# A change to a kernel

A Trainium2 kernel in raw Bass. Each change is traced through the code before it is run; then its result is given, and at the end why.

## The inputs

From the reference program:

~~~python
kernel_name = 'mk_hybrid_d2_jaxref_r8_12bae8'
~~~

The reference program's inputs, by name, type and shape:

~~~text
L0_attn_a_x: float32 [2, 512, 512]
L0_attn_a_w_q: float32 [512, 512]
L0_attn_a_w_k: float32 [512, 512]
L0_attn_a_w_v: float32 [512, 512]
L0_attn_a_w_o: float32 [512, 512]
L0_attn_b_W_in: float32 [2048, 512]
L0_attn_b_conv_w: float32 [1024, 4]
L0_attn_b_conv_b: float32 [1024]
L0_attn_b_W_x: float32 [64, 1024]
L0_attn_b_W_dt: float32 [1024, 32]
L0_attn_b_b_dt: float32 [1024]
L0_attn_b_A_log: float32 [1024, 16]
L0_attn_b_D: float32 [1024]
L0_attn_b_W_out: float32 [512, 1024]
L0_ffn_w_gate: float32 [1376, 512]
L0_ffn_b_gate: float32 [1376]
L0_ffn_w_up: float32 [1376, 512]
L0_ffn_b_up: float32 [1376]
L0_ffn_w_down: float32 [512, 1376]
L0_ffn_b_down: float32 [512]
L1_attn_a_wq: float32 [4096, 512]
L1_attn_a_wk: float32 [1024, 512]
L1_attn_a_wv: float32 [1024, 512]
L1_attn_a_wo: float32 [512, 4096]
L1_attn_b_w_gate: float32 [1376, 512]
L1_attn_b_w_up: float32 [1376, 512]
L1_attn_b_w_down: float32 [512, 1376]
L1_ffn_route_w: float32 [8, 512]
L1_ffn_A: float32 [8, 16, 512]
L1_ffn_Bw: float32 [8, 512, 16]
~~~

## The kernel

This version passes the check below. Parts that the changes do not touch are left out, as marked.

~~~python
from contextlib import ExitStack
import numpy as np
import concourse.bass as bass
from concourse import mybir
F32 = mybir.dt.float32
F32R = mybir.dt.float32r
I32 = mybir.dt.int32
BF16 = mybir.dt.bfloat16
ALU = mybir.AluOpType
ACT = mybir.ActivationFunctionType
AX = mybir.AxisListType
P = 128
B, L, H = 2, 512, 512
TT, HC = L // P, H // P
INTER = 1376
FK = -(-INTER // P)
# ... lines 17 to 19 left out
G_KV, G_REP, G_HD = 8, 4, 128
GH = G_KV * G_REP
SYS, IMG = 35, 107
E, R_LORA = 8, 16
EW = E * R_LORA + E
A_QUADS = A_HEADS // 4
# ... lines 26 to 32 stand in the diff
LN_EPS, RMS_EPS = 1e-5, 1e-6
RING, RING_IN = 8, 4
HL = L // 2
QS = 8
NG = 4
SEG = HL + 1
G_RING = 3
def unit_names():
    names = [("aq", m) for m in range(HC)] + [("ak", m) for m in range(HC)]
    names += [("av", c) for c in range(HC)] + [("ao", c) for c in range(HC)]
    names += [(w, k) for k in range(FK) for w in ("fg", "fu", "fd")]
    names += [(w, i) for i in range(DT) for w in ("mx", "mg", "mo")]
    names += [("gv", i) for i in range(2 * HC)] + [("gk", g) for g in range(G_KV)]
    names += [(w, h) for h in range(G_KV * G_REP) for w in ("gq", "go")]
    names += [(w, j, c) for j in range(len(TK_W)) for w in ("tg", "tu") for c in range(HC)]
    names += [("td", k) for k in range(FK)]
    return names
UNIT_AT = {n: i for i, n in enumerate(unit_names())}
def schedule():
    s = []
    def ffn(b):
        s = []
        for k in range(FK + 1):
            s += [("fproj", b, k), ("fmul", b, k)] if k < FK else []
# ... lines 57 to 64 left out
    def mix(a, c):
        out, done = [], 0
        for n, item in enumerate(a):
            out.append(item)
            want = (n + 1) * len(c) // len(a)
            out += c[done:want]
            done = want
        return out
    s += [("ln", 0), ("attn_qkv", 0), ("ln", 1), ("attn_heads", 0), ("attn_out", 0)]
    s += [("attn_qkv", 1), ("ln", 0), ("attn_heads", 1), ("attn_out", 1)]
    s += ffn(0)[:1] + [("ln", 1)] + ffn(0)[1:]
    s += ffn(1)[:1] + [("ln", 0)] + ffn(1)[1:2] + front(0) + mix(scan(0), ffn(1)[2:])
    s += back(0)[:1] + [("ln", 1)] + back(0)[1:]
    s += front(1) + [("ln", 0)] + mix(scan(1), ffn(0))
    s += back(1)[:1] + [("ln", 0)] + back(1)[1:]
# ... lines 80 to 86 stand in the diff
    if kind == "attn_qkv":
        return [("aq", m) for m in range(HC)] + [("ak", m) for m in range(HC)] + [("av", c) for c in range(HC)]
    if kind == "attn_out":
        return [("ao", c) for c in range(HC)]
    if kind == "fproj":
        return [("fg", item[2]), ("fu", item[2])]
    if kind == "fdown":
        return [("fd", item[2])]
    if kind == "mproj":
        return [("mx", i) for i in range(DT)]
    if kind == "mback":
        i = item[2]
        return ([("mg", i)] if i < DT else []) + ([("mo", i - 1)] if i else [])
    if kind == "gqa":
        out = [("gv", i) for i in range(2 * HC)] + [("gk", 0), ("gq", 0), ("gq", 1)]
        for h in range(GH):
            if h + 2 < GH:
                out.append(("gq", h + 2))
            if (h + 3) % G_REP == 0 and h + 3 < GH:
                out.append(("gk", (h + 3) // G_REP))
            if h % G_REP == 0 and h:
# ... lines 108 to 114 stand in the diff
def columns(widths):
    at, out = 0, {}
    for name, w in widths:
# ... lines 118 to 124 stand in the diff
unit_hi unit_split unit_used consts_ready eps_set negA_exp dve_step act_step x_added
ln_stat ln_sqrt ln_rows ln_turned ln_hi ln_lo
a_proj a_hi a_lo a_stack_out_0 a_stack_out_1 a_stack_in_0 a_stack_in_1 a_stack_in_2 a_v a_v_kept a_ones a_kept_ones
a_scores a_max a_max_split a_max_turned a_max_rows a_max_in_0 a_max_in_1 a_ones_in a_scores_T a_exp a_values a_quad_kept a_quad_turned a_normed o_turned o_hi o_lo a_out
f_gate f_up f_gated f_mul f_split f_acc
m_proj m_pad_zero m_pad m_conv m_silu m_ssm m_ssm_kept m_rms_in m_rms_sqrt m_rows m_turned m_rows_kept m_bc_out m_bc_in_0 m_bc_in_1
m_dt_pre m_dt_exp m_dt_ln m_dt_clip m_dt_sub m_dtx m_dA m_u m_h m_hc m_y m_y_kept
# ... lines 132 to 141 stand in the diff
        if it[0] == "fdown" and it[2] == FK - 1 or it[0] == "mback" and it[2] == DT:
            n = TT
        total += n
        done[it[1]] = total if n else done.get(it[1], 0)
    return done
def hybrid_layers(nc, x_d, units_d, const_d, small_d, bdown_d, out_d):
    items = schedule()
    order = [u for it in items for u in item_units(it)]
    down_units = [u for u, name in enumerate(order) if name[0] in ("fd", "mo", "td")]
    row_done = added_by_row(items)
    first_unit, n = [], 0
    for it in items:
        first_unit.append(n)
        n += len(item_units(it))
    with ExitStack() as ctx:
        def sb(name, shape, dt=F32):
            return ctx.enter_context(nc.sbuf_tensor(name, shape, dt))
        s = {n: ctx.enter_context(nc.semaphore(n)) for n in SEMS}
        unit_in = [s["unit_in_0"], s["unit_in_1"], s["unit_in_2"], s["unit_in_3"]]
        stack_in = [s["a_stack_in_0"], s["a_stack_in_1"], s["a_stack_in_2"]]
# ... lines 162 to 171 stand in the diff
        ra_lo = sb("ra_lo", [P, HC * EW], F32R)
        negA = sb("negA", [P, DT * N_ST])
        eps = sb("eps", [P, 2])
        x = sb("x_sb", [P, B, TT, H])
        hT_hi = sb("hT_hi", [P, B, HC, L], F32R)
        hT_lo = sb("hT_lo", [P, B, HC, L], F32R)
        w_in = sb("w_in", [P, RING_IN, 512])
        w_hi = sb("w_hi", [P, RING, 512], F32R)
        w_lo = sb("w_lo", [P, RING, 512], F32R)
# ... lines 181 to 188 stand in the diff
        areas["stages"] = (nc.sbuf_base + 4 * TT * H, ARENA)
        cuts = {}
# ... lines 191 to 197 stand in the diff
        xn = cut("n", TT * H, TT)
        a_v = cut("a", TT * A_HEADS * A_VW, TT)
        a_q, a_k = cut("a", 3 * 1024, 6, F32R), cut("a", 3 * 1024, 6, F32R)
        a_hi, a_lo = a_q[:, 4:6], a_k[:, 4:6]
        a_o = cut("a", TT * H, TT)
# ... lines 203 to 206 left out
        a_quad = cut("a", L)
        cuts["a_out"] = cuts["a"]
        a_pT = cut("a", 8 * L, 8)
        a_oT_hi, a_oT_lo = cut("a_out", HC * L, HC, F32R), cut("a_out", HC * L, HC, F32R)
        m_xs = cut("m", DT * L, DT)
        cuts["m_front"] = cuts["m"]
        m_bc = cut("m", 2 * N_ST * HL, 2 * N_ST)
        m_e, m_l, m_dt = cut("m_rows", 2 * HL, 2), cut("m_rows", 2 * HL, 2), cut("m_rows", 4 * HL, 4)
# ... lines 215 to 224 left out
        g_kc, g_qc = f_s[:, :], f_g[:, :]
        g_k0_hi, g_k0_lo = cut("g", 2 * P, 2, F32R), cut("g", 2 * P, 2, F32R)
        g_k_hi, g_k_lo = f_hi, f_lo
# ... lines 228 to 230 left out
        g_p = [g_pr[:, t * (t + 1) // 2 * P:(t + 1) * (t + 2) // 2 * P] for t in range(TT)]
        g_bank = [(0, 0), (0, P), (1, 0), (2, 0)]
        g_out_bank = [6, 3, 7, 3]
# ... lines 234 to 247 stand in the diff
        l_eq, l_rank, l_hot = cut("l", TT * E, TT), cut("l", TT * E, TT), cut("l", TT * E, TT)
        l_max, l_first = cut("l", TT), cut("l", TT)
        ps = ctx.enter_context(nc.psum_tensor("ps", [P, 8, 512], F32))
        def col(name, lo=0, hi=None):
            a, b = (CONST if name in CONST else SMALL)[name]
            t = const if name in CONST else small
            return t[:, a + lo:(a + hi if hi is not None else b)]
        def across(ap, n):
            return ap.unsqueeze(ap.ndim).broadcast_to(list(ap.shape) + [n])
        ident = col("ident")
        stack_d = nc.dram_tensor("stack_scratch", (B, 2, 3, A_HEADS, A_DK, L), F32, kind="Internal").ap()
        bc_d = nc.dram_tensor("bc_scratch", (B, 2 * N_ST, L), F32, kind="Internal").ap()
        def counting(eng, step=None):
            made, seen, uses = {}, {}, {}
            def did(ins, sem=None):
                sem = step if sem is None else sem
                ins.then_inc(sem, 1)
                made[sem.name] = made.get(sem.name, 0) + 1
                eng.wait_ge(sem, made[sem.name])
            def go(ins, sem=None):
                sem = step if sem is None else sem
                ins.then_inc(sem, 1)
                made[sem.name] = made.get(sem.name, 0) + 1
            def own(sem, back):
                if made.get(sem.name, 0) > back:
                    eng.wait_ge(sem, made[sem.name] - back)
            def need(sem, k=1):
                seen[sem.name] = seen.get(sem.name, 0) + k
                eng.wait_ge(sem, seen[sem.name])
            def reuse(name, sem, depth=1, step=1):
                uses[name] = uses.get(name, 0) + 1
                if uses[name] > depth:
                    eng.wait_ge(sem, step * (uses[name] - depth))
            def f_reuse():
# ... lines 282 to 289 left out
        def _(sp):
            c = counting(sp)
            sp.dma_start(x[:, 0], x_d[0].rearrange("(t p) h -> p t h", p=P)).then_inc(x_in[0], 16)
            sp.dma_start(const[:, :], const_d).then_inc(s["const_in"], 16)
# ... lines 294 to 307 left out
            sp.dma_start(small[:, :], small_d).then_inc(s["small_in"], 16)
            sp.dma_start(bdown[:, :], bdown_d.partition_broadcast(P)).then_inc(s["bdown_in"], 16)
            for n, it in enumerate(items):
                nxt = first_unit[n] + len(item_units(it))
                b = it[1]
                if it[0] == "attn_qkv":
                    load_units(first_unit[n] + 2 * HC)
                    for qk in range(2):
                        for m in range(HC):
                            if qk:
                                load_units(first_unit[n] + 2 * HC + m + 1)
                            for part, sem, src in ((0, s["a_hi"], a_hi), (1, s["a_lo"], a_lo)):
                                c["need"](sem)
# ... lines 321 to 324 left out
                elif it[0] == "attn_heads":
# ... lines 326 to 337 left out
                    for row in (A_ROWS, 64 + A_ROWS):
                        sp.dma_start(a_k[row:row + 2].bitcast(F32), a_quad[0:2].unsqueeze(1).broadcast_to([2, 6, L])).then_inc(s["a_ones_in"], 16)
# ... lines 340 to 355 left out
                elif it[0] == "scan" and it[2:] in ((0, DT - 1, 1), (1, 0, 0)):
                    load_units(first_unit[n] + RING_IN)
                    left = it[4] * QS // NG
                    sp.wait_ge(s["m_u"], (2 * b + 1) * DT * N_ST // NG - left)
                    sp.wait_ge(s["m_hc"], (2 * b + 1) * DT * N_ST // NG - left)
                    load_bc(b, 1, 1 - it[4])
# ... lines 362 to 364 left out
            for b in range(B):
                sp.wait_ge(s["x_added"], row_done[b])
                sp.dma_start(out_d[b].rearrange("(t p) h -> p t h", p=P), x[:, b]).then_inc(s["x_out"], 16)
            sp.wait_ge(s["x_out"], 16 * B)
        @block.gpsimd
        def _(pool):
# ... lines 371 to 374 left out
            def split_units(upto):
                while at["u"] < min(upto, len(order)):
                    u = at["u"]
                    raw, r = w_in[:, u % RING_IN], u % RING
                    pool.wait_ge(unit_in[u % RING_IN], 16 * (u // RING_IN + 1))
                    if u >= RING:
                        pool.wait_ge(s["unit_used"], u - RING + 1)
                    c["did"](nc.gpsimd.tensor_scalar(w_hi[:, r], raw, 1.0, 1.0, ALU.mult, ALU.mult), s["unit_hi"])
                    c["did"](nc.gpsimd.tensor_tensor(w_lo[:, r], raw, w_hi[:, r].bitcast(F32), ALU.subtract), s["unit_split"])
# ... lines 384 to 394 stand in the diff
                        if name[0] not in ("gk", "gq"):
                            continue
                        split_units(first_unit[n] + min(k + RING - 1, len(names)))
                        need(s["g_swap"], 2)
                        sw = g_sw[:, ropes["all"] % 2]
                        c["did"](nc.gpsimd.tensor_tensor(sw, sw, col("sin"), ALU.mult), s["g_rot"])
                        ropes["all"] += 1
                        if name[0] == "gq":
                            need(s["g_q_high"])
                            r = ropes["q"] % 2
                            c["did"](nc.gpsimd.tensor_tensor(g_q_lo[:, r], g_qk[:, r], g_q_hi[:, r].bitcast(F32), ALU.subtract), s["g_q_split"])
                            ropes["q"] += 1
                    split_units(first_unit[n] + len(names))
                else:
                    split_units(first_unit[n] + len(item_units(it)))
        @block.tensor
        def _(pe):
# ... lines 412 to 416 left out
            def claim(bank, sem):
                if bank in drained:
                    pe.wait_ge(*drained[bank])
                drains[sem.name] = drains.get(sem.name, 0) + 1
                drained[bank] = (sem, drains[sem.name])
                return ps[:, bank]
            def mm(out, lhsT, rhs, start, stop, sem=None):
                ins = T.matmul(out, lhsT, rhs, start=start, stop=stop)
                if sem is not None:
                    ins.then_inc(sem, 1)
# ... lines 427 to 429 left out
            def mm3(out, lhi, llo, rhi, rlo, start, stop, sem=None):
                mm(out, llo, rhi, start, False)
                mm(out, lhi, rlo, False, False)
                mm(out, lhi, rhi, False, stop, sem)
            def turn(out, in_, sem=None):
                ins = T.transpose(out, in_, ident)
                if sem is not None:
                    ins.then_inc(sem, 1)
# ... lines 438 to 445 left out
            def project(bank_ap, name, b, sem):
                hi, lo = unit(name)
                for k in range(HC):
                    w = slice(k * P, (k + 1) * P)
                    mm3(bank_ap, hi[:, w], lo[:, w], hT_hi[:, b, k], hT_lo[:, b, k], k == 0, k == HC - 1,
                        sem if k == HC - 1 else None)
                release()
            def rows(bank_ap, names, src_hi, src_lo, t, width, sem):
                for k in range(HC):
                    hi, lo = unit(names[k], k)
                    w = slice(t * P, (t + 1) * P)
                    mm3(bank_ap[:, 0:width], src_hi[:, k, w], src_lo[:, k, w], hi[:, 0:width], lo[:, 0:width],
                        k == 0, k == HC - 1, sem if k == HC - 1 else None)
            def turn_tiles(src, turned, drain):
                for k in range(HC):
                    o = claim(k, drain)
# ... lines 462 to 475 left out
            def attn_heads(b):
                if b == 0:
                    need(s["a_kept_ones"], 2 * TT)
                def maxima(k):
                    j, bank = k // TT - 1, 6 + (k // TT - 1) % 2
# ... lines 481 to 483 left out
                for k in range(TT * A_QUADS + A_LAG + 3):
                    j, r = k // TT, k % TT
                    w = slice(r * P, (r + 1) * P)
                    if j < A_QUADS:
# ... lines 488 to 490 left out
                        for pair in range(2):
                            slot, bank = j % 3 * 2 + pair, pair * 2
# ... lines 493 to 528 left out
            def attn_out(b):
# ... lines 530 to 535 left out
            def down(name, k, last, split, acc, kp=P):
                need(split)
                hi, lo = unit(name)
                for t in range(TT):
                    if k == 0:
                        claim(t, s["x_added"])
                    w = slice(t * P, (t + 1) * P)
                    mm3(ps[:, t], f_hi[0:kp, k % 2, w], f_lo[0:kp, k % 2, w], hi[0:kp], lo[0:kp], k == 0, k == last,
                        acc if k == last else None)
                release()
# ... lines 546 to 593 left out
            def gqa(b):
# ... lines 595 to 598 left out
                def claim_rope(bank):
                    o = claim(bank, s["g_swap"])
                    drains["g_swap"] += 1
                    drained[bank] = (s["g_swap"], drains["g_swap"])
# ... lines 603 to 607 left out
                def scores(h):
# ... lines 609 to 613 left out
                    for t in range(TT):
                        bank, at_s = g_bank[t]
# ... lines 616 to 639 left out
                def out_rows(g, tiles):
                    if 0 in tiles:
                        need(s["g_lo"], G_REP)
                    for t in tiles:
                        o = claim(g_out_bank[t], s["x_added"])
                        for r in range(G_REP):
                            hi, lo = unit(("go", g * G_REP + r), r)
# ... lines 647 to 668 left out
                out_rows(G_KV - 1, range(TT))
            def lora(b):
                for t in range(TT):
                    o = claim(4 + t // 2, s["l_read"]) if t % 2 == 0 else ps[:, 4 + t // 2]
                    a, w = t % 2 * EW, slice(t * P, (t + 1) * P)
                    for k in range(HC):
                        mm3(o[:, a:a + EW], hT_hi[:, b, k, w], hT_lo[:, b, k, w], ra_hi[:, k * EW:(k + 1) * EW],
                            ra_lo[:, k * EW:(k + 1) * EW], k == 0, k == HC - 1, s["l_h"] if k == HC - 1 and t % 2 else None)
                need(s["l_wh"])
                o = claim(6, s["l_kept"])
                for t in range(TT):
                    turn(o[:, t * P:(t + 1) * P], l_wh[:, t], s["l_turned"] if t == TT - 1 else None)
# ... lines 681 to 701 stand in the diff
            for n, it in enumerate(items):
                if n == 1:
                    pe.wait_ge(s["small_in"], 16)
                    pe.wait_ge(s["consts_ready"], 1)
                if it[0] in stages:
                    stages[it[0]](*it[1:])
# ... lines 708 to 714 stand in the diff
                need(s["ln_stat"])
                did(A(sd[:, :], mv[:, :, 1], ACT.Sqrt, bias=eps[:, 0:1]), s["ln_sqrt"])
                for k in range(HC):
                    need(s["ln_turned"])
                    did(A(hT_hi[:, b, k], ps[:, k], ACT.Copy), s["ln_hi"])
            def attn_qkv(b):
                for m in range(2 * HC):
                    need(s["a_proj"])
                    reuse(f"a_hi{m % 2}", stack_out[m % 2], 1, 3 * 16)
                    did(A(a_hi[:, m % 2], ps[:, 4 + m % 2], ACT.Copy), s["a_hi"])
                for t in range(TT):
                    need(s["a_v"])
                    did(A(a_v[:, t].rearrange("p (h d) -> p h d", h=A_HEADS)[:, :, 0:A_DK], ps[:, t].rearrange("p (h d) -> p h d", h=A_HEADS), ACT.Copy),
                        s["a_v_kept"])
            def attn_heads(b):
                def maxima(k):
                    j, bank = k // TT - 1, 6 + (k // TT - 1) % 2
                    if k % TT == 0 and 0 <= j < A_QUADS:
                        need(s["a_max_turned"])
                        reuse(f"max_in{j % 2}", max_in[j % 2], 1, 2 * 16)
                        go(A(a_max_T[0:32, j % 2], ps[0:32, bank, 0:P], ACT.Copy), s["a_max_rows"])
                for k in range(TT * A_QUADS + A_LAG + 3):
                    kQ = k - A_LAG - 5
                    if kQ >= 0 and kQ % TT == 0:
                        quad = kQ // TT
                        act.wait_ge(s["a_values"], TT * (A_QUADS * b + quad + 1))
                        reuse("a_quad", s["a_quad_turned"])
# ... lines 742 to 752 left out
            def attn_out(b):
# ... lines 754 to 802 left out
            def gqa(b):
# ... lines 804 to 807 left out
                def swap(bank):
# ... lines 809 to 814 left out
                def exp(t):
                    bank, at_s = g_bank[t]
                    if t % 2 == 0:
                        need(s["g_shift"])
                    if heads_done["g"]:
                        act.wait_ge(s["g_turned"], heads_done["g"] * TT)
                    did(A(g_p[t], g_s0 if t == 0 else ps[:, bank, at_s:at_s + (t + 1) * P], ACT.Exp, bias=g_sh[:, t:t + 1],
                          scale=G_HD ** -0.5, accum_out=g_sum[:, t:t + 1]), s["g_exp"])
                def keep_turned(t):
                    act.wait_ge(s["g_turned"], heads_done["g"] * TT + t + 1)
                    if heads_done["g"]:
                        act.wait_ge(s["g_values"], heads_done["g"])
                    did(A(g_pT[:, 0:t + 1, t * P:(t + 1) * P], ps[:, 4 + t % 2, 0:(t + 1) * P].rearrange("p (a c) -> p a c", c=P),
                          ACT.Copy), s["g_pT_act"])
                def keep_values(h):
                    need(s["g_values"])
                    if h % G_REP == 0:
                        reuse("g_a_hi", s["g_out"], 1, TT)
                    did(A(g_a_hi[:, h % G_REP], ps[:, 6], ACT.Copy), s["g_hi"])
                swap(3)
                swap(7)
                swap(7)
                for h in range(GH):
                    exp(0)
                    exp(1)
                    late = h % G_REP == 1 and h > 1
                    if h and not late:
# ... lines 842 to 844 left out
                    if late:
# ... lines 846 to 848 left out
                    if h + 2 < GH:
                        swap(7)
                    if (h + 3) % G_REP == 0 and h + 3 < GH:
                        swap(3)
                    keep_turned(3)
                    heads_done["g"] += 1
                keep_values(GH - 1)
# ... lines 856 to 886 stand in the diff
            for n, it in enumerate(items):
                if n == 1:
                    act.wait_ge(s["small_in"], 16)
                    did(A(negA[:, :], col("A_log"), ACT.Exp), s["negA_exp"])
                    act.wait_ge(s["consts_ready"], 1)
                if it[0] == "fmul" or it[0] == "mback" and it[2] < DT:
                    c["skip_f"]()
                if it[0] in stages:
                    stages[it[0]](*it[1:])
        @block.vector
        def _(dve):
# ... lines 898 to 904 stand in the diff
                did(V.tensor_tensor(lo, src, hi.bitcast(F32), ALU.subtract), sem)
            def add_rows(b, t, bank):
                go(V.tensor_tensor(x[:, b, t], x[:, b, t], ps[:, bank], ALU.add), s["x_added"])
            def ln(b):
                own(s["x_added"], 0)
                for t in range(TT):
                    go(V.bn_stats(stat[:, t], x[:, b, t]))
                own(s["dve_step"], 0)
                for t in range(TT - 1):
                    go(V.bn_aggr(mv[:, t], stat[:, t]))
# ... lines 915 to 917 left out
                for t in range(TT):
                    go(V.tensor_scalar(xn[:, t], x[:, b, t], mv[:, t, 0:1], sd[:, t:t + 1], ALU.subtract, ALU.mult), s["ln_rows"])
                for k in range(HC):
                    need(s["ln_hi"])
                    go(V.tensor_tensor(hT_lo[:, b, k], ps[:, k], hT_hi[:, b, k].bitcast(F32), ALU.subtract), s["ln_lo"])
            def attn_qkv(b):
                if b == 0:
                    heads = a_v.rearrange("p t (h d) -> p t h d", h=A_HEADS)
                    for t in range(TT):
                        go(V.memset(heads[:, t, :, A_DK:A_DK + 1], 1.0), s["a_kept_ones"])
                        go(V.memset(heads[:, t, :, A_DK + 1:A_VW], 0.0), s["a_kept_ones"])
# ... lines 929 to 959 left out
            def attn_out(b):
# ... lines 961 to 966 left out
            def add_accumulators(b, acc):
                for t in range(TT):
                    need(acc)
                    add_rows(b, t, t)
# ... lines 971 to 1008 left out
            def scan(b, half, i, q):
# ... lines 1010 to 1050 left out
                for g in range(q * QS // NG, (q + 1) * QS // NG):
# ... lines 1052 to 1073 left out
                    rows = m_st[:, slot:slot + NG, 1:SEG]
# ... lines 1075 to 1088 left out
            def gqa(b):
                def times_cos(out, bank, sem):
                    need(sem)
                    did(V.tensor_tensor(out, ps[:, bank], col("cos"), ALU.mult), s["g_cos"])
                def rope(out, part):
                    need(s["g_rot"])
                    did(V.tensor_tensor(out, part, g_sw[:, done["swap"] % 2], ALU.add), s["g_roped"])
# ... lines 1096 to 1108 left out
                def top(t, src=None):
                    bank, at_s = g_bank[t]
# ... lines 1111 to 1119 left out
                def keep_turned(t):
                    dve.wait_ge(s["g_turned"], done["g"] * TT + t + 1)
                    if done["g"]:
                        dve.wait_ge(s["g_values"], done["g"])
# ... lines 1124 to 1128 left out
                def add(t):
# ... lines 1130 to 1136 left out
                for h in range(GH):
# ... lines 1138 to 1140 left out
                    did(V.tensor_tensor(g_s0, ps[:, 0, 0:P], col("key_scale"), ALU.mult))
                    did(V.tensor_tensor(g_s0, g_s0, col("mask"), ALU.add))
# ... lines 1143 to 1169 left out
                    done["g"] += 1
                values_low(GH - 1)
                for t in range(TT):
                    add(t)
            def lora(b):
# ... lines 1175 to 1177 left out
                logits, er = l_h[:, :, E * R_LORA:EW], E * R_LORA
                did(V.reduce_max(l_max, logits, AX.X))
                did(V.tensor_tensor(l_eq, logits, across(l_max, E), ALU.is_equal))
                did(V.tensor_tensor(l_rank, l_eq, col("rev").unsqueeze(1).broadcast_to([P, TT, E]), ALU.mult))
                did(V.reduce_max(l_first, l_rank, AX.X))
                did(V.tensor_tensor(l_hot, l_rank, across(l_first, E), ALU.is_equal))
                did(V.tensor_tensor(l_hot, l_hot, across(l_max, E), ALU.mult))
                for t in range(TT):
                    did(V.tensor_tensor(l_wh[:, t].rearrange("p (e r) -> p e r", e=E), l_h[:, t, 0:er].rearrange("p (e r) -> p e r", e=E),
                                        across(l_hot[:, t], R_LORA), ALU.mult), s["l_wh"] if t == TT - 1 else None)
# ... lines 1188 to 1259 stand in the diff
            did(V.memset(eps[:, 1:2], RMS_EPS), s["eps_set"])
            dve.wait_ge(x_in[0], 16)
            for n, it in enumerate(items):
                if n == 1:
# ... lines 1264 to 1267 left out
                    did(V.tensor_copy(ident_r[:, :], ident))
                    did(V.tensor_copy(mask_r[:, :], col("mask")))
                    split(ra_hi[:, :], ra_lo[:, :], col("route_A"), None)
                    dve.wait_ge(s["negA_exp"], 1)
                    did(V.tensor_scalar(negA[:, :], negA[:, :], -1.0, None, ALU.mult), s["consts_ready"])
                if it[0] in stages:
                    stages[it[0]](*it[1:])
def unit_block(name, w):
    def out_tile(m, rows):
        part = np.zeros((P, H), np.float32)
        part[:rows.shape[0]] = rows
# ... lines 1279 to 1283 left out
    kind, k = name[0], name[1]
    r = slice(k * P, (k + 1) * P)
    if kind in ("aq", "ak", "fg", "fu", "mx", "gq", "gk"):
# ... lines 1287 to 1291 left out
    if kind in ("av", "ao", "fd", "mo", "go", "td"):
        src = w[dict(av="L0_attn_a_w_v", ao="L0_attn_a_w_o", fd="L0_ffn_w_down", mo="L0_attn_b_W_out", go="L1_attn_a_wo",
                     td="L1_attn_b_w_down")[kind]]
# ... lines 1295 to 1355 left out
~~~

## The check

Each version is built for the chip and then run in the instruction-level simulator with its race detector on. The run must end, and the outputs must be finite and agree with the reference within bounds. A version can fail by a data race, a semaphore race, a deadlock, NaN or inf, wrong values, a read of memory that it has not written, or a refusal by the build. The simulator fills memory that was never written with NaN and refuses most reads of bytes that still belong to an earlier tile. The race detector takes semaphore waits and drains, with what follows from them, as order. Queue order serves between TensorE's matmuls and transposes, except in the row-tile case below; on another engine it does not order a compute instruction's write after an earlier compute instruction's read, whatever the distance. It also counts as data races, when nothing orders them, two engines on one PSUM bank and 32-partition quadrant, reads included; two matmuls from different row tiles of one tiling mode into one bank and quadrant; and two Pool instructions in which different Q7 cores both read or both write the same 16 partitions, the cores being counted from each operand's start partition. A wait on an engine's compute instruction covers its earlier compute instructions. Most reads of SBUF or PSUM bytes last written under another tensor's name are refused, padding included.

## Change 1, to the kernel above

~~~diff
--- before.py
+++ after.py
@@ -26,7 +26,7 @@
 A_ROWS = 3 * A_DK
 A_LAG = 6
 A_VW = 32
-BITS = 5
+K_BITS = 31
 ARENA = 19300
 TOPK = INTER // 2
 TK_W = [512, 512, INTER - 1024]
@@ -80,7 +80,7 @@
     s += [("ln", 1)] + ffn(1) + [("ln", 1)]
     s += [("gqa", 0), ("gqa", 1)]
     both = [("ln", 0), ("ln", 1)], [("lora", 0), ("lora", 1)]
-    s += both[0] + both[1] + both[0] + [("topk", 0), ("topk", 1)] + both[0] + both[1]
+    s += both[0] + both[1] + both[0] + [("topk", 1)] + both[0] + both[1]
     return s
 def item_units(item):
     kind = item[0]
@@ -108,7 +108,7 @@
                 out += [("go", h - G_REP + r) for r in range(G_REP)]
         return out + [("go", GH - G_REP + r) for r in range(G_REP)]
     if kind == "topk":
-        return [(w, j, c) for j in range(len(TK_W)) for w in ("tg", "tu") for c in range(HC)] + [("td", k) for k in range(FK)]
+        return [(w, j, c) for w in ("tg", "tu") for j in range(len(TK_W)) for c in range(HC)] + B * [("td", k) for k in range(FK)]
     return []
 def scan_group(b, half, i, g):
     return ((2 * b + half) * DT + i) * (N_ST // NG) + g
@@ -118,7 +118,7 @@
         out[name] = (at, at + w)
         at += w
     return out, at
-CONST, CONST_W = columns([("ident", P), ("mask", P), ("key_scale", P), ("cos", L), ("sin", L), ("rev", E)])
+CONST, CONST_W = columns([("ident", P), ("rev", E), ("mask", P), ("key_scale", P), ("cos", L), ("sin", L)])
 SMALL, SMALL_W = columns([("b_gate", FK), ("b_up", FK), ("conv_w", DT * K_CONV), ("conv_b", DT), ("b_dt", DT), ("D", DT),
                           ("A_log", DT * N_ST), ("W_x", DT * 64), ("W_dt", D_IN), ("route_A", HC * (E * R_LORA + E)), ("Bw", H)])
 SEMS = """const_in small_in bdown_in x_in_0 x_in_1 x_out unit_in_0 unit_in_1 unit_in_2 unit_in_3
@@ -132,10 +132,10 @@
 g_v g_v_kept g_k g_q g_swap g_cos g_rot g_roped g_q_high g_k_split g_q_split g_scores g_shift g_exp g_p g_turned g_pT_act g_pT_dve
 g_values g_hi g_lo g_out
 l_h l_read l_wh l_turned l_kept l_out
-k_bits k_cand k_count k_mask k_gate k_up k_silu k_up_kept k_abs k_masked k_turned k_hi k_lo k_acc
+k_bits k_cand_0 k_cand_1 k_less_0 k_less_1 k_count_0 k_count_1 k_thr k_diff k_mask k_gate k_up k_silu k_up_kept k_abs k_masked k_turned k_hi k_lo k_acc
 """.split()
 def added_by_row(items):
-    per = dict(attn_out=TT, gqa=TT * G_KV, lora=TT, topk=TT)
+    per = dict(attn_out=TT, gqa=TT * G_KV, lora=TT, topk=B * TT)
     total, done = 0, {}
     for it in items:
         n = per.get(it[0], 0)
@@ -162,10 +162,12 @@
         x_in = [s["x_in_0"], s["x_in_1"]]
         bc_in = [s["m_bc_in_0"], s["m_bc_in_1"]]
         max_in = [s["a_max_in_0"], s["a_max_in_1"]]
+        cand, less, count = ([s[f"k_{n}_{b}"] for b in range(B)] for n in ("cand", "less", "count"))
         stack_out = [s["a_stack_out_0"], s["a_stack_out_1"]]
-        const = sb("const_sb", [P, CONST_W])
-        small = sb("small_sb", [P, SMALL_W])
-        bdown = sb("bdown", [P, H])
+        tables = sb("tables", [P, CONST_W + SMALL_W])
+        const, small = tables[:, 0:CONST_W], tables[:, CONST_W:]
+        loose = sb("loose", [P, 3 * 512])
+        bdown, f_g, f_s = loose[:, 0:H], loose[:, 512:1024], loose[:, 1024:1536]
         ident_r = sb("ident_r", [P, P], F32R)
         mask_r = sb("mask_r", [P, P], F32R)
         ra_hi = sb("ra_hi", [P, HC * EW], F32R)
@@ -181,8 +183,6 @@
         stat = sb("stat", [P, TT, 6])
         mv = sb("mv", [P, TT, 2])
         sd = sb("sd", [P, TT])
-        f_g = sb("f_g", [P, 512])
-        f_s = sb("f_s", [P, 512])
         f_hi = sb("f_hi", [P, 2, 512], F32R)
         f_lo = sb("f_lo", [P, 2, 512], F32R)
         areas = {"rows": (nc.sbuf_base, TT * H)}
@@ -191,7 +191,7 @@
         def cut(stage, words, parts=1, dt=F32):
             at = cuts.get(stage, 0)
             cuts[stage] = at + words
-            base, size = areas["rows" if stage in ("n", "l", "m_rows") else "stages"]
+            base, size = areas["rows" if stage in ("n", "l", "m_rows", "k_rows") else "stages"]
             assert cuts[stage] <= size, (stage, cuts[stage])
             t = nc.alloc_sbuf_tensor_at(f"{stage}_{at}", [P, words * 4 // mybir.dt.size(dt)], dt, offset=base + 4 * at, align_bytes=4)
             return t[:, :] if parts == 1 else t[:, :].rearrange("p (a c) -> p a c", a=parts)
@@ -234,14 +234,19 @@
         g_pT = cut("g", TT * L, TT)
         g_a_hi, g_a_lo = cut("g", G_REP * L, G_REP, F32R), cut("g", G_REP * L, G_REP, F32R)
         g_max, g_sh, g_sum, g_inv = cut("g", TT), cut("g", TT), cut("g", TT), cut("g", TT)
-        k_s, k_u, k_abs = cut("k", TT * INTER, TT), cut("k", TT * INTER, TT), cut("k", TT * INTER, TT)
-        k_eq = cut("k", INTER)
-        k_junk = cut("k", INTER, 2, BF16)
-        k_sign = k_eq[:, :].bitcast(BF16)
-        k_sum, k_low, k_high = cut("k", 2), cut("k", 2, 1, I32), cut("k", 2, 1, I32)
-        k_cnt, k_drop = cut("k", TT), cut("k", TT)
-        k_t, k_cand, k_ok = cut("k", TT, 1, I32), cut("k", TT, 1, I32), cut("k", TT, 1, I32)
-        k_bit = cut("k", BITS, 1, I32)
+        k_free = CONST["mask"][0]
+        k_tiles = [cut("k", INTER) for _ in range(14)] + [cut("k_rows", INTER), loose[:, 0:INTER]]
+        k_tiles += [tables[:, k_free + n * INTER:k_free + (n + 1) * INTER] for n in range(2)]
+        assert k_free + 2 * INTER + INTER // 2 <= CONST_W + SMALL["Bw"][0]
+        k_s, k_abs = [k_tiles[b * TT:(b + 1) * TT] for b in range(B)], [k_tiles[(B + b) * TT:(B + b + 1) * TT] for b in range(B)]
+        k_eq, k_rank = k_tiles[2 * B * TT:]
+        k_junk = k_eq.bitcast(BF16).rearrange("p (a c) -> p a c", a=2)
+        k_sign = k_rank.bitcast(BF16).rearrange("p (a c) -> p a c", a=2)
+        k_spare = tables[:, k_free + 2 * INTER:k_free + 2 * INTER + INTER // 2].bitcast(BF16)
+        k_cnt, k_diff, k_drop = cut("k_rows", B * TT, B), cut("k_rows", B * TT, B), cut("k_rows", B * TT, B)
+        k_cand, k_no = cut("k_rows", B * TT, B, I32), cut("k_rows", B * TT, B, I32)
+        k_low, k_high, k_up = cut("k_rows", 2, 1, I32), cut("k_rows", 2, 1, I32), cut("k_rows", 2, 1, I32)
+        k_bit = cut("k_rows", K_BITS + 1, 1, I32)
         l_h = cut("l", TT * EW, TT)
         l_wh = cut("l", TT * P, TT)
         l_whT = cut("l", L)
@@ -384,11 +389,15 @@
                     at["u"] += 1
             for n, it in enumerate(items):
                 if it[0] == "topk":
-                    split_units(first_unit[n] + 2 * len(TK_W) * HC)
-                    for t in range(TT):
-                        need(s["k_mask"])
-                        c["did"](nc.gpsimd.tensor_tensor(k_s[:, t], k_u[:, t], k_abs[:, t], ALU.mult), s["k_masked"])
-                    split_units(first_unit[n] + len(item_units(it)))
+                    downs = first_unit[n] + 2 * len(TK_W) * HC
+                    split_units(downs + RING - HC)
+                    for b in range(B):
+                        for t in range(TT):
+                            if b and t == 2:
+                                split_units(downs + FK + 2)
+                            need(s["k_mask"])
+                            c["did"](nc.gpsimd.tensor_tensor(k_s[b][t], k_s[b][t], k_abs[b][t], ALU.mult), s["k_masked"])
+                        split_units(downs + (b + 1) * FK)
                 elif it[0] == "gqa":
                     names = item_units(it)
                     for k, name in enumerate(names):
@@ -681,21 +690,23 @@
                 need(s["l_kept"])
                 for t in range(TT):
                     mm(claim(t, s["x_added"]), l_whT[:, t * P:(t + 1) * P], col("Bw"), True, True, s["l_out"])
-            def topk(b):
-                for j, w in enumerate(TK_W):
-                    for kind, sem, drain, bank in (("tg", s["k_gate"], s["k_silu"], 0), ("tu", s["k_up"], s["k_up_kept"], 4)):
-                        for t in range(TT):
-                            rows(claim(bank + t, drain), [(kind, j, k) for k in range(HC)], hT_hi[:, b], hT_lo[:, b], t, w, sem)
+            def topk(_):
+                for kind, sem, drain in (("tg", s["k_gate"], s["k_silu"]), ("tu", s["k_up"], s["k_up_kept"])):
+                    for j, w in enumerate(TK_W):
+                        for b in range(B):
+                            for t in range(TT):
+                                rows(claim(b * TT + t, drain), [(kind, j, k) for k in range(HC)], hT_hi[:, b], hT_lo[:, b], t, w, sem)
                         release(HC)
-                need(s["k_masked"], TT)
-                for k in range(FK + 1):
-                    if k < FK:
-                        kp = min(P, INTER - k * P)
-                        o = claim(4 + k % 2, s["k_lo"])
-                        for t in range(TT):
-                            turn(o[0:kp, t * P:(t + 1) * P], k_s[:, t, k * P:k * P + kp], s["k_turned"] if t == TT - 1 else None)
-                    if k:
-                        down(("td", k - 1), k - 1, FK - 1, s["k_lo"], s["k_acc"], min(P, INTER - (k - 1) * P))
+                for b in range(B):
+                    need(s["k_masked"], TT)
+                    for k in range(FK + 1):
+                        if k < FK:
+                            kp = min(P, INTER - k * P)
+                            o = claim(4 + k % 2, s["k_lo"])
+                            for t in range(TT):
+                                turn(o[0:kp, t * P:(t + 1) * P], k_s[b][t][:, k * P:k * P + kp], s["k_turned"] if t == TT - 1 else None)
+                        if k:
+                            down(("td", k - 1), k - 1, FK - 1, s["k_lo"], s["k_acc"], min(P, INTER - (k - 1) * P))
             stages = dict(ln=ln, attn_qkv=attn_qkv, attn_heads=attn_heads, attn_out=attn_out, fproj=fproj, fdown=fdown, mproj=mproj, mssm=mssm, mturn=mturn,
                           scan=scan, mback=mback, gqa=gqa, lora=lora, topk=topk)
             pe.wait_ge(s["const_in"], 16)
@@ -708,7 +719,7 @@
         @block.scalar
         def _(act):
             c = counting(act, s["act_step"])
-            did, go, need, reuse = c["did"], c["go"], c["need"], c["reuse"]
+            did, go, need, reuse, own = c["did"], c["go"], c["need"], c["reuse"], c["own"]
             A = nc.scalar.activation
             heads_done = {"g": 0, "swap": 0, "counts": 0}
             def ln(b):
@@ -856,31 +867,36 @@
             def lora(b):
                 need(s["l_turned"])
                 did(A(l_whT, ps[:, 6], ACT.Copy), s["l_kept"])
-            def topk(b):
+            def topk(_):
                 lo = 0
                 for w in TK_W:
+                    for b in range(B):
+                        for t in range(TT):
+                            need(s["k_gate"])
+                            did(A(k_s[b][t][:, lo:lo + w], ps[:, b * TT + t, 0:w], ACT.Silu), s["k_silu"])
+                            go(A(k_abs[b][t][:, lo:lo + w], k_s[b][t][:, lo:lo + w], ACT.Abs), s["k_abs"])
+                    lo += w
+                own(s["k_abs"], 0)
+                for n in range(K_BITS):
+                    for b in range(B):
+                        act.wait_ge(cand[b], n + 1)
+                        for r in range(2):
+                            if n + b:
+                                act.wait_ge(count[1 - b], 2 * (n + b - 1) + r + 1)
+                            A(k_sign[:, r], k_abs[b][2 + r], ACT.Sign, bias=k_cand[:, b].bitcast(F32)[:, 2 + r:3 + r], scale=-1.0,
+                              accum_out=k_diff[:, b, 2 + r:3 + r]).then_inc(count[b], 1)
+                for b in range(B):
+                    need(s["k_thr"])
                     for t in range(TT):
-                        need(s["k_gate"])
-                        did(A(k_s[:, t, lo:lo + w], ps[:, t, 0:w], ACT.Silu), s["k_silu"])
-                        did(A(k_abs[:, t, lo:lo + w], k_s[:, t, lo:lo + w], ACT.Abs), s["k_abs"])
-                    lo += w
-                first = heads_done["counts"]
-                def one_bit(counts, cands):
-                    act.wait_ge(s["k_cand"], cands + 1)
-                    for r in range(2):
-                        A(k_sign[:, r * INTER:(r + 1) * INTER], k_abs[:, 2 + r], ACT.Sign, bias=k_cand.bitcast(F32)[:, 2 + r:3 + r], scale=-1.0,
-                          accum_out=k_sum[:, r:r + 1]).then_inc(s["k_count"], 1)
-                    act.wait_ge(s["k_count"], counts + 2)
-                one_bit(first, first // 2)
-                with act.Fori(0, 30 // BITS) as r:
-                    for j in range(BITS):
-                        one_bit(r * (2 * BITS) + (first + 2 + 2 * j), r * BITS + (first // 2 + 1 + j))
-                heads_done["counts"] += 62
-                for k in range(FK):
-                    kp = min(P, INTER - k * P)
-                    need(s["k_turned"])
-                    c["f_reuse"]()
-                    did(A(f_hi[0:kp, k % 2], ps[0:kp, 4 + k % 2], ACT.Copy), s["k_hi"])
+                        own(s["k_diff"], 0)
+                        go(A(k_spare, k_abs[b][t], ACT.Sign, bias=k_cand[:, b].bitcast(F32)[:, t:t + 1], scale=-1.0,
+                             accum_out=k_diff[:, b, t:t + 1]), s["k_diff"])
+                for b in range(B):
+                    for k in range(FK):
+                        kp = min(P, INTER - k * P)
+                        need(s["k_turned"])
+                        c["f_reuse"]()
+                        go(A(f_hi[0:kp, k % 2], ps[0:kp, 4 + k % 2], ACT.Copy), s["k_hi"])
             stages = dict(ln=ln, attn_qkv=attn_qkv, attn_heads=attn_heads, attn_out=attn_out, fmul=fmul, mproj=mproj, mssm=mssm, mturn=mturn,
                           scan=scan, mback=mback, gqa=gqa, lora=lora, topk=topk)
             act.wait_ge(s["eps_set"], 2)
@@ -898,7 +914,7 @@
             c = counting(dve, s["dve_step"])
             did, go, need, reuse = c["did"], c["go"], c["need"], c["reuse"]
             V = nc.vector
-            done = {"g": 0, "bits": 0, "cands": 0, "swap": 0}
+            done = {"g": 0, "low": 0, "swap": 0}
             own, held = c["own"], []
             def split(hi, lo, src, sem):
                 did(V.tensor_copy(hi, src))
@@ -1188,72 +1204,92 @@
                 for t in range(TT):
                     need(s["l_out"])
                     add_rows(b, t, t)
-            def topk(b):
-                lo = 0
-                for w in TK_W:
-                    for t in range(TT):
-                        need(s["k_up"])
-                        need(s["k_silu"])
-                        did(V.tensor_tensor(k_u[:, t, lo:lo + w], ps[:, 4 + t, 0:w], k_s[:, t, lo:lo + w], ALU.mult), s["k_up_kept"])
-                    lo += w
-                need(s["k_abs"], TT * len(TK_W))
-                did(V.memset(k_t, 0))
-                for j in range(BITS):
-                    go(V.memset(k_bit[:, j:j + 1], 1 << 30 - j))
-                did(V.memset(k_ok, 0))
-                cands, steps, counts = done["cands"], done["bits"], 2 * done["cands"]
-                def one_bit(j, cands, steps, counts):
-                    V.tensor_scalar(k_cand, k_t, k_bit[:, j:j + 1], None, ALU.bitwise_or).then_inc(s["k_cand"], 1)
-                    dve.wait_ge(s["k_cand"], cands + 1)
+            def topk(_):
+                def count_low(b, n):
+                    dve.wait_ge(cand[b], n + 1)
                     for t in range(2):
-                        V.tensor_scalar(k_junk[:, t], k_abs[:, t], k_cand.bitcast(F32)[:, t:t + 1], None, ALU.is_lt, ALU.add,
-                                        accum_out=k_cnt[:, t:t + 1]).then_inc(s["k_bits"], 1)
-                    dve.wait_ge(s["k_bits"], steps + 2)
-                    V.tensor_scalar(k_ok[:, 0:2], k_cnt[:, 0:2], TOPK - 0.5, -1.0, ALU.is_lt, ALU.mult).then_inc(s["k_bits"], 1)
-                    dve.wait_ge(s["k_count"], counts + 2)
-                    V.tensor_scalar(k_ok[:, 2:4], k_sum, 2.0 * TOPK - INTER - 0.5, -1.0, ALU.is_lt, ALU.mult).then_inc(s["k_bits"], 1)
-                    dve.wait_ge(s["k_bits"], steps + 4)
-                    V.scalar_tensor_tensor(k_t, k_ok, k_bit[:, j:j + 1], k_t, ALU.bitwise_and, ALU.bitwise_or).then_inc(s["k_bits"], 1)
-                    dve.wait_ge(s["k_bits"], steps + 5)
-                def next_bits(shift, steps):
-                    V.tensor_scalar(k_bit, k_bit, shift, None, ALU.logical_shift_right).then_inc(s["k_bits"], 1)
-                    dve.wait_ge(s["k_bits"], steps + 1)
-                one_bit(0, cands, steps, counts)
-                next_bits(1, steps + 5)
-                with dve.Fori(0, 30 // BITS) as r:
-                    for j in range(BITS):
-                        one_bit(j, r * BITS + (cands + 1 + j), r * (5 * BITS + 1) + (steps + 6 + 5 * j), r * (2 * BITS) + (counts + 2 + 2 * j))
-                    next_bits(BITS, r * (5 * BITS + 1) + (steps + 6 + 5 * BITS))
-                done["cands"] += 31
-                done["bits"] += 6 + 30 // BITS * (5 * BITS + 1)
-                thr = k_t.bitcast(F32)
-                late, up = k_t[:, 2:4], k_ok[:, 2:4]
-                for t in range(2, TT):
-                    go(V.tensor_scalar(k_junk[:, t - 2], k_abs[:, t], thr[:, t:t + 1], None, ALU.is_le, ALU.add, accum_out=k_cnt[:, t:t + 1]))
-                own(s["dve_step"], 0)
-                did(V.tensor_scalar(up, k_cnt[:, 2:4], TOPK - 0.5, None, ALU.is_lt))
-                go(V.tensor_scalar(k_low, late, 0xFFFF, None, ALU.bitwise_and))
-                did(V.tensor_scalar(k_high, late, 16, None, ALU.logical_shift_right))
-                did(V.tensor_tensor(k_low, k_low, up, ALU.add))
-                did(V.tensor_scalar(up, k_low, 16, None, ALU.logical_shift_right))
-                go(V.tensor_scalar(k_low, k_low, 0xFFFF, None, ALU.bitwise_and))
-                did(V.tensor_tensor(k_high, k_high, up, ALU.add))
-                did(V.tensor_scalar(k_high, k_high, 16, None, ALU.logical_shift_left))
-                did(V.tensor_tensor(late, k_high, k_low, ALU.bitwise_or))
-                for t in range(TT):
-                    th = thr[:, t:t + 1]
-                    did(V.tensor_scalar(k_junk[:, 0], k_abs[:, t], th, None, ALU.is_lt, ALU.add, accum_out=k_cnt[:, t:t + 1]))
-                    did(V.tensor_scalar(k_drop[:, t:t + 1], k_cnt[:, t:t + 1], -1.0, TOPK + 0.5, ALU.mult, ALU.add))
-                    did(V.tensor_scalar(k_eq, k_abs[:, t], th, None, ALU.is_equal))
-                    did(V.tensor_tensor_scan(k_s[:, t], k_eq, k_eq, 0.0, ALU.add, ALU.max))
-                    did(V.scalar_tensor_tensor(k_eq, k_s[:, t], k_drop[:, t:t + 1], k_eq, ALU.is_gt, ALU.mult))
-                    did(V.scalar_tensor_tensor(k_abs[:, t], k_abs[:, t], th, k_eq, ALU.is_gt, ALU.add), s["k_mask"])
-                for k in range(FK):
+                        if n + b:
+                            dve.wait_ge(less[1 - b], 2 * (n + b - 1) + t + 1)
+                        V.tensor_scalar(k_junk[:, t], k_abs[b][t], k_cand[:, b].bitcast(F32)[:, t:t + 1], None, ALU.is_lt, ALU.add,
+                                        accum_out=k_cnt[:, b, t:t + 1]).then_inc(less[b], 1)
+                def update(b, n):
+                    bit = float(1 << K_BITS - 1 - n)
+                    dve.wait_ge(less[b], 2 * (n + 1))
+                    go(V.tensor_scalar(k_no[:, b, 0:2], k_cnt[:, b, 0:2], TOPK - 0.5, bit, ALU.is_ge, ALU.mult))
+                    dve.wait_ge(count[b], 2 * (n + 1))
+                    did(V.tensor_scalar(k_no[:, b, 2:4], k_diff[:, b, 2:4], 2.0 * TOPK - INTER - 0.5, bit, ALU.is_ge, ALU.mult))
+                    V.scalar_tensor_tensor(k_cand[:, b], k_cand[:, b], k_bit[:, n + 1:n + 2], k_no[:, b], ALU.bitwise_or, ALU.bitwise_xor)\
+                        .then_inc(cand[b], 1)
+                def multiply_up(n):
+                    j, b, t = n // (B * TT), n // TT % B, n % TT
+                    y = k_s[b][t][:, 512 * j:512 * j + TK_W[j]]
+                    need(s["k_up"])
+                    go(V.tensor_tensor(y, ps[:, b * TT + t, 0:TK_W[j]], y, ALU.mult), s["k_up_kept"])
+                def threshold(b):
+                    c_b = k_cand[:, b]
+                    late, thr = c_b[:, 2:4], c_b.bitcast(F32)
+                    dve.wait_ge(cand[b], K_BITS + 1)
+                    for t in range(2, TT):
+                        dve.wait_ge(less[1], 2 * K_BITS)
+                        go(V.tensor_scalar(k_junk[:, t - 2], k_abs[b][t], thr[:, t:t + 1], None, ALU.is_le, ALU.add, accum_out=k_cnt[:, b, t:t + 1]))
+                    own(s["dve_step"], 0)
+                    did(V.tensor_scalar(k_up, k_cnt[:, b, 2:4], TOPK - 0.5, None, ALU.is_lt))
+                    go(V.tensor_scalar(k_low, late, 0xFFFF, None, ALU.bitwise_and))
+                    did(V.tensor_scalar(k_high, late, 16, None, ALU.logical_shift_right))
+                    did(V.tensor_tensor(k_low, k_low, k_up, ALU.add))
+                    did(V.tensor_scalar(k_up, k_low, 16, None, ALU.logical_shift_right))
+                    go(V.tensor_scalar(k_low, k_low, 0xFFFF, None, ALU.bitwise_and))
+                    did(V.tensor_tensor(k_high, k_high, k_up, ALU.add))
+                    did(V.tensor_scalar(k_high, k_high, 16, None, ALU.logical_shift_left))
+                    did(V.tensor_tensor(late, k_high, k_low, ALU.bitwise_or), s["k_thr"])
+                def mask(b, t):
+                    th = k_cand[:, b].bitcast(F32)[:, t:t + 1]
+                    drop, equal = k_drop[:, b, t:t + 1], k_cnt[:, b, t:t + 1]
+                    did(V.tensor_scalar(k_eq, k_abs[b][t], th, None, ALU.is_equal, ALU.add, accum_out=equal))
+                    if b and t:
+                        low()
+                    need(s["k_diff"])
+                    did(V.tensor_tensor(drop, equal, k_diff[:, b, t:t + 1], ALU.subtract))
+                    go(V.tensor_scalar(drop, drop, 0.5, 0.5, ALU.mult, ALU.add))
+                    did(V.tensor_tensor_scan(k_rank, k_eq, k_eq, 0.0, ALU.add, ALU.max))
+                    if b:
+                        low()
+                    did(V.scalar_tensor_tensor(k_eq, k_rank, drop, k_eq, ALU.is_gt, ALU.mult))
+                    did(V.scalar_tensor_tensor(k_abs[b][t], k_abs[b][t], th, k_eq, ALU.is_gt, ALU.add), s["k_mask"])
+                    if b:
+                        low()
+                def low():
+                    k = done["low"] % FK
+                    done["low"] += 1
                     kp = min(P, INTER - k * P)
                     need(s["k_hi"])
                     c["f_reuse"]()
                     go(V.tensor_tensor(f_lo[0:kp, k % 2], ps[0:kp, 4 + k % 2], f_hi[0:kp, k % 2].bitcast(F32), ALU.subtract), s["k_lo"])
-                add_accumulators(b, s["k_acc"])
+                for n in range(K_BITS):
+                    go(V.memset(k_bit[:, n:n + 1], 1 << K_BITS - 1 - n))
+                did(V.memset(k_bit[:, K_BITS:K_BITS + 1], 0))
+                need(s["k_abs"], B * TT * len(TK_W))
+                for b in range(B):
+                    V.memset(k_cand[:, b], 1 << K_BITS - 1).then_inc(cand[b], 1)
+                for n in range(K_BITS):
+                    count_low(0, n)
+                    if n:
+                        update(1, n - 1)
+                    count_low(1, n)
+                    if 2 <= n < 2 + B * TT * len(TK_W):
+                        multiply_up(n - 2)
+                    update(0, n)
+                threshold(0)
+                update(1, K_BITS - 1)
+                threshold(1)
+                dve.wait_ge(count[1], 2 * K_BITS)
+                for b in range(B):
+                    for t in range(TT):
+                        mask(b, t)
+                add_accumulators(0, s["k_acc"])
+                for k in range(FK):
+                    low()
+                add_accumulators(1, s["k_acc"])
             stages = dict(ln=ln, attn_qkv=attn_qkv, attn_heads=attn_heads, attn_out=attn_out, fmul=fmul, fdown=fdown, mproj=mproj, mssm=mssm,
                           scan=scan, mback=mback, gqa=gqa, lora=lora, topk=topk)
             did(V.memset(eps[:, 0:1], LN_EPS), s["eps_set"])
~~~

### Trace

1. Hunks in order.
 - `BITS` becomes `K_BITS = 31`; one ("topk", 1) item replaces two; topk units are all "tg", all "tu", then td twice; `CONST` is reordered.
 - Semaphores become cand/less/count per batch row plus `k_thr`, `k_diff`; topk's `added_by_row` entry is B*TT.
 - `const` and `small` become slices of `tables`; `bdown`, `f_g`, `f_s` become slices of `loose`; a `k_rows` stage sits in the "rows" area.
 - Eighteen k tiles replace the old buffers.
 - Pool interleaves unit splits with the masked products; PE uses banks 0-7 for gate, then up; ACT and DVE run both rows' searches interleaved; `low()` calls sit inside `mask(1, t)`.

2. Space and indices. The "k" stage takes 14*1376 = 19264 words against ARENA 19300. `k_rows` takes 1376 + 5*8 + 3*2 + 32 = 1454 against 2048. `k_free` = 128+8 = 136, so k_eq is words 136-1511 of `tables`, k_rank 1512-2887 and k_spare 2888-3575. The code asserts that this ends before Bw. `loose` supplies 1376 of 1536 words. The slices give k_s tiles 0-7, k_abs 8-15, and k_eq, k_rank as 16 and 17. All fit.

3. Are bytes overwritten that are needed later? After topk only ln and lora run. They use `ident` (words 0-127), `rev` (128-135), Bw, and `ra_hi`/`ra_lo`, which are separate tensors. mask, key_scale, cos and sin serve gqa, which is finished. bdown, f_g and f_s serve stages that are also finished. The overlays are slices of one tensor, so the name does not change. Host packing of const is in left-out lines.

4. Does DVE's unguarded `V.memset(k_bit...)` overwrite `xn` while PE still transposes it? `k_bit` lies at words 1422-1453 of the rows area, inside xn. In `ln(1)` DVE did `need(s["ln_hi"])` for each k; ACT's ln_hi follows ln_turned, so the fourth covers all transposes. ACT's write of k_abs[1][2] over xn follows k_gate from PE, later than those transposes. Ordered.

5. Gate and up counts. PE claims bank b*TT+t in order kind, j, b, t; ACT drains in j, b, t, and `multiply_up(n)` decodes j = n//8, b = n//4%2, t = n%4. First trip n=0: j 0, bank 0. Middle n=13: j 1, b 1, t 1, bank 5. Last n=23: j 2, bank 7, width 352. The guard `2 <= n < 26` fits in 31 rounds. The up claims of j 0 wait on k_silu for the same bank, the later ones on k_up_kept. In-place writes to k_s follow `need(s["k_abs"], 24)`, so ACT's Abs reads are over.

6. Search rounds. cand[b] is 1 after the memset; round n waits for n+1, and `update(b, 30)` makes 32 = K_BITS+1, which `threshold` waits for. `update` waits for less[b] and count[b] at 2(n+1): 2 at first, 32 at n=15, 62 last. All readers of k_cand are finished before the in-place write. The second k_no write is a `did`, whose wait on dve_step also covers the first. The next k_no write follows `count_low`'s wait on cand, so the previous read is over.

7. Shared scratch. `count_low(0,n)` waits less[1] >= 2(n-1)+t+1, and `count_low(1,n)` waits less[0] >= 2n+t+1: exactly the previous writer of k_junk[:, t]. ACT's k_sign uses the same formula on count. k_spare is guarded by `own(s["k_diff"], 0)`. k_rank, which aliases k_sign, is first written by DVE after count[1] reaches 62. No unordered pair appears.

8. Arithmetic. "no" is bit*(count >= TOPK-0.5); (cand | next bit) ^ no clears a refused bit, and k_bit[31] = 0 closes the last round. Powers of two up to 2^30 are exact in fp32; the Trainium skill's vector pages give fp32 arithmetic and exact raw bit operations for AND, OR and XOR. In `mask`, diff = less - greater, so less = (INTER + diff - eq)/2 and TOPK + 0.5 - less = 0.5 + (eq - diff)/2, because 2*TOPK = INTER. This matches `0.5, 0.5` on `equal - k_diff`. The +1 correction for columns 2 and 3 is kept, and ACT's final Sign pass runs after k_thr, with the corrected threshold. The values agree with the removed formula.

9. Does `mask` overwrite k_abs while ACT reads it? `need(s["k_diff"])` is taken per tile in ACT's order b, t, before the final write of k_abs[b][t]. Pool multiplies after k_mask, which also covers DVE's earlier multiplications into k_s. Closed.

10. Deadlock across Pool, PE, ACT and DVE. `low()` inside mask(1, .): t=0 makes 2, t=1..3 make 3 each, 11 = FK in total; eleven more follow add_accumulators(0). Pool first splits to downs+4; unit downs+3 needs unit_used = downs-4, the release of tu j=1, which depends on DVE's rounds but on no masked product. Then four products for b=0 release PE. `split_units(downs + FK)` ends at unit downs+10, which needs td 0-2 released, hence lows 0-2; these fall in mask(1,0) and mask(1,1), which never wait on Pool's b=1 products. At t=2, unit downs+12 needs td 0-4, hence low 4, the last of mask(1,1). Turn 10 on PE follows down(8), whose unit is already in the ring or is split as earlier tds release. No cycle.

11. Second row on PE. For b=1, `down` at k=0 claims banks 0-3 on x_added, which add_accumulators(0) supplies after the eleventh down's k_acc; that needs nothing of b=1. Drain counts run in the same order on both sides: rows of b=0, then b=1. The k_lo claims on banks 4 and 5 continue cumulatively, and `done["low"] % FK` restarts k at 0, so kp and bank parity match PE. f_hi is written with `go`, but each write follows `need(s["k_turned"])`, and PE's turn 0 of b=1 comes after the last down of b=0; `f_reuse` waits for an earlier down too; its body is left out, while `down_units` lists both passes.

12. `added_by_row` counts 8 for the single topk item, equal to two add_accumulators of 4; later lora items set the final row counts, so the output DMA waits remain right. The Trainium skill's PSUM page says that two engines on one bank and quadrant collide: during the lows DVE reads bank 4 or 5 only after k_hi, and PE rewrites it only after k_lo.

13. Forecast: no fault follows from the printed lines. The riskiest new access is `low()` inside `mask(1, t)`, since it ties DVE to Pool's progress; the partial `split_units(downs + FK + 2)` and the independence of mask(1, .) from Pool close it. Left-out host packing and bitcasts on sliced patterns leave some doubt. A pass is expected.

Verdict before the run: it passes the check (chance of passing: 82 in 100).

### Result

The version passed the check.

## Why change 1 passed

A near version deadlocked:

~~~text
DeadlockException: Deadlock detected!
simulate(): machine quiescent with 7 timeline(s) still parked — deadlock:
  Core 0: PL waits for PE, PE waits for PL.
  Core 0: PL is stuck at I-4123 (TensorScalarPtr, kernel.py:387): unit_used (Sem112) is 392 and must be >= 393. PE I-16131 (Matmult, kernel.py:433) would add 4, but comes 11 instructions after I-16118, where PE is stuck; 22 more instructions would add to it.
  Core 0: PE is stuck at I-16118 (EventSemaphore, just before kernel.py:444): k_masked (Sem231) is 0 and must be >= 4. PL I-4146 (TensorTensor, kernel.py:399) would add 1, but comes 12 instructions after I-4123, where PL is stuck; 7 more instructions would add to it.
[cut]
~~~

From that version to this one:

~~~diff
--- before.py
+++ after.py
@@ -391,5 +391,5 @@
                 if it[0] == "topk":
                     downs = first_unit[n] + 2 * len(TK_W) * HC
-                    split_units(downs + RING)
+                    split_units(downs + RING - HC)
                     for b in range(B):
                         for t in range(TT):
~~~

The likeliest break was the first split in Pool's topk branch, which runs before Pool makes any `k_masked` product. Unit u waits for `unit_used` >= u - 7 (`u - RING + 1`).

With `split_units(downs + RING - HC)` the last unit is downs+3. It needs downs-4, which the releases through "tu" j=1 supply. PE reaches them without `k_masked`, so Pool goes on to its four products for b=0 and PE passes `need(s["k_masked"], TT)`.

The near version split to `downs + RING`. Pool stuck with `unit_used` at 392 and 393 wanted. That fits downs = 396 and unit downs+4. The missing increment is a Matmult that "would add 4", HC units, and it comes after PE's stuck wait for `k_masked` >= 4. So the last `release(HC)` takes effect only at a matmul behind that wait, likely the first of `down` for td 0, while Pool's products stood behind the split.

The rule comes from the code (ring reuse against `unit_used`) and the message (where the 4 are added). The body of `release` is not printed. The pass shows the simulator ends; a chip run is not run.

The trace in hindsight. Step 10 decided it: "unit downs+3 needs unit_used = downs-4" is the bound that the near version overstepped by one unit at its first stuck wait.

One part of step 10 is likely false: "hence low 4, the last of mask(1,1)". The message puts the held increment on a later Matmult, so td 4's release likely rides on down(5), which needs low 5, the first low() of mask(1,2). Likewise td 0-2 then need lows 0-3. No cycle follows, because that low does not wait for Pool's b=1 products. Two phrases are too wide as written: step 13's "independence of mask(1, .) from Pool" holds only for Pool's b=1 products, since the lows in `mask(1, t)` follow PE's wait for the b=0 `k_masked`; and step 11's "needs nothing of b=1" holds only for PE's and Pool's b=1 work, since low 10 stands in `mask(1, 3)` on DVE.

Step 10 rested on left-out `release` and `unit`, step 11 on `f_reuse`, step 3 on host packing. The pass settles these doubts for the simulator.

To carry over. When a producer fills a ring ahead of work that its consumer waits for, compute the highest slot release that the prefill needs, and check which consumer instruction really makes that increment and whether it sits behind the wait.
